# A change to a kernel

A Trainium2 kernel in raw Bass. Each change is traced through the code before it is run; then its result is given, and at the end why.

## The inputs

From the reference program:

~~~python
kernel_name = 'mk_decoder_preln_d1_seqx_r4_97a3f2'
~~~

The reference program's inputs, by name, type and shape:

~~~text
x: float32 [32, 112, 256]
ctx_1024: float32 [32, 375, 256]
L0_attn_wq: float32 [256, 8, 128]
L0_attn_wk: float32 [256, 8, 128]
L0_attn_wv: float32 [256, 8, 128]
L0_attn_wo: float32 [8, 128, 256]
L0_ffn_w1: float32 [1024, 256]
L0_ffn_b1: float32 [1024]
L0_ffn_w2: float32 [256, 1024]
L0_ffn_b2: float32 [256]
~~~

## The kernel

This version passes the check below. Parts that the changes do not touch are left out, as marked.

~~~python
from contextlib import ExitStack
from typing import Any, NamedTuple
import numpy as np
import concourse.bass as bass
from concourse import mybir
F32 = mybir.dt.float32
F16 = mybir.dt.float16
F32R = mybir.dt.float32r
BF16 = mybir.dt.bfloat16
I16 = mybir.dt.int16
I32 = mybir.dt.int32
ACT = mybir.ActivationFunctionType
ALU = mybir.AluOpType
AX_X = mybir.AxisListType.X
P = 128
BANK = 512
SLOTS = 4
UNROLL = 4
LN_EPS, RMS_EPS = 1e-5, 1e-6
QK_SCALE = 1.0 / 128.0
QK_LIFT = 32.0
GELU_C0 = float(np.sqrt(2.0 / np.pi))
GELU_C1 = GELU_C0 * 0.044715
ACT_FRAC, W_FRAC = 16.0, 64.0
Q_MIN, Q_MAX = -128.0, 127.0
ROTARY_BASE = 2500
W_PEAK = 2.0 ** -15
W_FLOOR = 1e-33
TURN = (1, 0, 2, 3)
V_DROP = 16.0
EXPONENT = 0x7F800000
class Batch(NamedTuple):
    off: int
    def plus(self, d):
        return Batch(self.off + d)
    def inside(self, total):
        return 0 <= self.off < total
    def has(self, d):
        return self.off >= d
    @property
    def at(self):
        return slice(self.off, self.off + 1)
def done(j):
    return j.off + 1
def landed_once(j):
    return 16 * (j.off + 1)
def landed(j):
    return 16 * (j.off // SLOTS) + 16
def is_first(j):
    return j.off == 0
def decoder_layer(nc, x, ctx_rows, ctx_cols, wq, wk, wv, wo, w1_cols, b1, w2_cols, b2, tables, out):
    B, T, M = x.shape
    S = ctx_rows.shape[1]
    _, H, D = wq.shape
    HD = H * D
    F = b1.shape[0]
    MC = M // P
    FC = F // P
    SC = 3
    SP = S // SC
    HH = H // 2
    HALF = D // 2
    VW = D + 1
    OH = BANK // VW
    assert S == SC * SP and D == P and HH * T <= BANK and SP <= P and B % SLOTS == 0 and T % 16 == 0
    with ExitStack() as stack:
        def sb(name, shape, dt=F32):
            return stack.enter_context(nc.sbuf_tensor(name, shape, dt))
        def sem(name):
            return stack.enter_context(nc.semaphore(name))
# ... lines 71 to 147 left out
        psum = stack.enter_context(nc.psum_tensor("psum", [P, 8, BANK], F32))
# ... lines 149 to 176 left out
        xn2_done, xn2T_ready, xn2T_copied, h_ready, h_squared, h_u_done = map(sem, ("xn2_done", "xn2T_ready", "xn2T_copied", "h_ready", "h_squared", "h_u_done"))
        tanh_done, g_done, ctxout_ready, x3_done, x3_stats_done, x3_rstd_done = map(sem, ("tanh_done", "g_done", "ctxout_ready", "x3_done", "x3_stats_done", "x3_rstd_done"))
        x3b_done, xq_int_done, xq_done, f0_ready, f1_ready, f0_int_done = map(sem, ("x3b_done", "xq_int_done", "xq_done", "f0_ready", "f1_ready", "f0_int_done"))
        f1_int_done, f0_q_done, f1_q_done, f2_ready, out_done, q_squared = map(sem, ("f1_int_done", "f0_q_done", "f1_q_done", "f2_ready", "out_done", "q_squared"))
# ... lines 181 to 201 left out
            def load_weights():
                sp.wait_ge(w_lo_done, 3 * MC)
                sp.dma_start(w1_raw, w1_cols).then_inc(w1_in, 16)
                sp.dma_start(w2_raw, w2_cols).then_inc(w2_in, 16)
            def load_ctxT(j):
                sp.dma_start(ctxT[:, j.off % 2], ctx_cols[j.at].rearrange("o (c p) s -> (o p) c s", p=P)).then_inc(
                    ctxT_landed[j.off % SLOTS], 16)
            def transpose_xq(j):
                sp.wait_ge(xq_done, done(j))
                sp.dma_start_transpose(xqT[:, :, :], xq[:, :]).then_inc(xqT_landed, 16)
            def load_x(j):
                if j.off < 2:
                    return
                if j.has(4):
                    sp.wait_ge(x2_done, done(j.plus(-4)))
                sp.dma_start(x_in[:, j.off % SLOTS, :], x[j.at].rearrange("o t m -> (o t) m")).then_inc(x_landed[j.off % SLOTS], 16)
            def transpose_k(j):
                sp.wait_ge(k_lo_done, done(j))
                sp.dma_start_transpose(qkT[:, 1], qk16[:, 1].rearrange("t l n -> t (l n)")).then_inc(kT_landed, 16)
            def store_out(j):
                if j.off >= B - 2:
                    sp.wait_ge(out_done, done(j))
                sp.dma_start(out[j.at].rearrange("o t m -> (o t) m"), y_out[:, j.off % SLOTS, :]).then_inc(out_stored[j.off % SLOTS], 16)
            def transpose_q(j):
                sp.wait_ge(q_lo_done, done(j))
                sp.dma_start_transpose(qkT[:, 0], qk16[:, 0].rearrange("t l n -> t (l n)")).then_inc(qT_landed, 16)
            def transpose_o(j):
                sp.wait_ge(o_lo_done, done(j))
                sp.dma_start_transpose(oT16[:, :, :], o16[:, :, :].rearrange("t l n -> t (l n)")).then_inc(oT_landed, 16)
            def load_ctx(j):
                sp.dma_start(ctx_in[:, j.off % 2], ctx_rows[j.at].rearrange("o (p c) m -> (o p) c m", c=SC)).then_inc(
                    ctx_landed[j.off % SLOTS], 16)
            def transpose_x(j):
                sp.wait_ge(xn_lo_done, done(j))
                if j.has(1):
                    sp.wait_ge(v1_ready, done(j.plus(-1)))
                sp.dma_start_transpose(xT16[:, :, :], xn16[:, :, :].rearrange("t l n -> t (l n)")).then_inc(xT_landed, 16)
            def body(i):
                a, c, d, e, g, i = (Batch(i + 3), Batch(i + 1), Batch(i - 0), Batch(i - 1), Batch(i - 3), Batch(i - 5))
                if e.inside(B):
                    load_ctxT(e)
                if g.inside(B):
                    transpose_xq(g)
                if a.inside(B):
                    load_x(a)
                if c.inside(B):
                    if c.off == 0:
                        load_weights()
                    transpose_k(c)
                if i.inside(B):
                    store_out(i)
                if c.inside(B):
                    transpose_q(c)
                if d.inside(B):
                    transpose_o(d)
                if e.inside(B):
                    load_ctx(e)
                if a.inside(B):
                    transpose_x(a)
# ... lines 261 to 273 left out
            def carry_wait():
                pool.tensor_tensor(pool_cell[:, :], pool_cell[:, :], pool_cell[:, :], ALU.mult)
            def root_weights():
                for n in TURN:
                    pool.wait_ge(w_sq_done, TURN.index(n) + 1)
                    pool.tensor_tensor(w_root[:, n:n + 1], w_sq[:, n:n + 1], nhalf[:, 0:1], ALU.pow).then_inc(w_root_done, 1)
            def variance_x(j):
                pool.wait_ge(x_stats_done, done(j))
                pool.tensor_tensor(ve[0][:, :], mv[0][:, 1:2], ln_eps[:, :], ALU.add).then_inc(x_var_done, 1)
            def add_b2(j):
                if j.has(1):
                    pool.wait_ge(out_done, done(j.plus(-1)))
                pool.tensor_tensor(x3b[:, :], x3[:, :], b2_rows[:, :], ALU.add).then_inc(x3b_done, 1)
            def root_x(j):
                pool.wait_ge(x_var_done, done(j))
                pool.tensor_tensor(rstd[0][:, :], ve[0][:, :], nhalf[0:T, 0:1], ALU.pow).then_inc(x_rstd_done, 1)
            def turn_k(j):
                pool.wait_ge(k_sin_done, done(j))
                pool.tensor_tensor(turn_c[:, 1, :], turn_c[:, 1, :], turn_s[:, 1, :], ALU.add).then_inc(k_turned, 1)
            def rms_root_k(j):
                pool.wait_ge(k_summed, done(j))
                if is_first(j):
                    pool.wait_ge(eps_done, TURN.index(1) + 1)
                pool.tensor_tensor(ms[:, 1, :], ss[:, 1, :], rms_eps[:, 1, :], ALU.add).then_inc(k_ms_done, 1)
                pool.wait_ge(k_ms_done, done(j))
                pool.tensor_tensor(rms[:, 1, :], ms[:, 1, :], nhalf[0:T, 0:H], ALU.pow).then_inc(k_rms_done, 1)
            def mask_later_keys(j):
                pool.wait_ge(exp_done, done(j))
                carry_wait()
                p = p_sb.rearrange("k (h t) -> k h t", h=H)
                pool.affine_select(out=p, in_=p, compare_op=ALU.is_ge, fill=0.0, base=0,
                                   pattern=[[0, H], [1, T]], channel_multiplier=-1).then_inc(p_done, 1)
            def root_x3(j):
                pool.wait_ge(x3_stats_done, done(j))
                pool.tensor_tensor(rstd[2][:, :], ve[2][:, :], nhalf[0:T, 0:1], ALU.pow).then_inc(x3_rstd_done, 1)
            def rms_root_q(j):
                pool.wait_ge(q_summed, done(j))
                if is_first(j):
                    pool.wait_ge(eps_done, TURN.index(0) + 1)
                pool.tensor_tensor(ms[:, 0, :], ss[:, 0, :], rms_eps[:, 0, :], ALU.add).then_inc(q_ms_done, 1)
                pool.wait_ge(q_ms_done, done(j))
                pool.tensor_tensor(rms[:, 0, :], ms[:, 0, :], nhalf[0:T, 0:H], ALU.pow).then_inc(q_rms_done, 1)
            def root_x2(j):
                pool.wait_ge(x2_stats_done, done(j))
                pool.tensor_tensor(ve[1][:, :], mv[1][:, 1:2], ln_eps[:, :], ALU.add).then_inc(x2_var_done, 1)
                pool.wait_ge(x2_var_done, done(j))
                pool.tensor_tensor(rstd[1][:, :], ve[1][:, :], nhalf[0:T, 0:1], ALU.pow).then_inc(x2_rstd_done, 1)
            def body(i):
                a, b, c, d, f, g = (Batch(i + 3), Batch(i + 2), Batch(i + 1), Batch(i - 0), Batch(i - 2), Batch(i - 3))
                if a.inside(B):
                    variance_x(a)
                if g.inside(B):
                    add_b2(g)
                if a.inside(B):
                    root_x(a)
                    if a.off == 0:
                        root_weights()
                if b.inside(B):
                    turn_k(b)
                    rms_root_k(b)
                if c.inside(B):
                    mask_later_keys(c)
                if f.inside(B):
                    root_x3(f)
                if b.inside(B):
                    rms_root_q(b)
                if d.inside(B):
                    root_x2(d)
# ... lines 342 to 344 left out
        def _(dve):
            def fixed(out_, in_):
                return dve.tensor_scalar(out_, in_, Q_MAX, Q_MIN, ALU.min, ALU.max)
            def heads(ap):
                return ap.rearrange("t (h d) -> t h d", h=H)
            def turn_cos(w, ps):
                return dve.tensor_tensor(turn_c[:, w, :].rearrange("t (b h d) -> t b h d", b=2, d=D),
                                         ps.rearrange("t b (h d) -> t b h d", d=D),
                                         cos_t[:, :].unsqueeze(1).unsqueeze(1).broadcast_to([T, 2, HH, D]), ALU.mult)
            def turn_sin(w, ps):
                halves = ps.rearrange("t b (h two f) -> t (b h) two f", two=2, f=HALF)[:, :, ::-1, :]
                table = sin_t[:, :].rearrange("t (two f) -> t two f", two=2).unsqueeze(1).broadcast_to([T, H, 2, HALF])
                return dve.tensor_tensor(turn_s[:, w, :].rearrange("t (h two f) -> t h two f", two=2, f=HALF), halves, table, ALU.mult)
            def bound_weights(n):
                dve.wait_ge(w_summed, TURN.index(n) + 1)
                dve.tensor_scalar(w_sq[:, n:n + 1], w_sum_ps[:, n:n + 1], W_FLOOR, None, ALU.max).then_inc(w_sq_done, 1)
            def lift_weights(n):
                dve.wait_ge(w_root_done, TURN.index(n) + 1)
                dve.tensor_scalar(w_lift[:, n:n + 1].bitcast(I32), w_root[:, n:n + 1].bitcast(I32), EXPONENT, None,
                                  ALU.bitwise_and).then_inc(w_lift_done, 1)
                dve.wait_ge(w_lift_done, TURN.index(n) + 1)
                lift = w_lift[0:T, n:n + 1]
                if n < 2:
                    if n == TURN[0]:
                        dve.wait_ge(const_done, 6)
                    dve.tensor_scalar(rms_eps[:, n, :], eps_0[:, :], lift, lift, ALU.mult, ALU.mult).then_inc(eps_done, 1)
            def split_projection(n):
                for c in range(MC):
                    dve.wait_ge(w_hi_done, TURN.index(n) * MC + c + 1)
                    dve.scalar_tensor_tensor(out=wqkv[:, 1, c, n, :], in0=w_raw[:, c, n, :], scalar=w_lift[:, n:n + 1],
                                             in1=wqkv[:, 0, c, n, :], op0=ALU.mult, op1=ALU.subtract).then_inc(w_lo_done, 1)
            def split_wo():
                dve.wait_ge(wo_done, 1)
                dve.scalar_tensor_tensor(out=wo16[:, 1, :, :], in0=wo_raw[:, :, :], scalar=w_lift[:, 3:4], in1=wo16[:, 0, :, :],
                                         op0=ALU.mult, op1=ALU.subtract).then_inc(wo_done, 1)
                dve.tensor_scalar(o_unit[:, :], w_lift[0:T, 2:3], w_lift[0:T, 3:4], 1.0 / V_DROP,
                                  ALU.mult, ALU.mult).then_inc(o_unit_done, 1)
                dve.wait_ge(o_unit_done, 1)
                dve.reciprocal(y_unit[:, :], o_unit[:, :]).then_inc(y_unit_done, 1)
            def prepare_projections():
                one, two, three = TURN[0:3]
                bound_weights(one)
                bound_weights(two)
                lift_weights(one)
                lift_weights(two)
                split_projection(one)
                bound_weights(three)
                lift_weights(three)
                split_projection(two)
                split_projection(three)
                dve.wait_ge(table_in, 32)
            def prepare_wo():
                bound_weights(3)
                lift_weights(3)
                split_wo()
            def clip_weights(n):
                dve.wait_ge(w_int_done, n + 1)
                dst = (w1T[:, :, :, :].rearrange("p m c f -> p (m c f)"), w2T[:, :, :].rearrange("p c m -> p (c m)"))[n]
                fixed(dst, (w1_int[:, :], w2_int[:, :])[n]).then_inc(w_q_done, 1)
            def fixed_biases():
                dve.wait_ge(b_in, 32)
                dve.tensor_scalar(b1_int[:, :], b1_raw[:, :], W_FRAC, None, ALU.mult).then_inc(b_int_done, 1)
                dve.tensor_scalar(b2_int[:, :], b2_raw[:, :], W_FRAC, None, ALU.mult).then_inc(b_int_done, 1)
                dve.wait_ge(b_int_done, 2)
                fixed(b1_clip[:, :], b1_int[:, :]).then_inc(b_clip_done, 1)
                fixed(b2_clip[:, :], b2_int[:, :]).then_inc(b_clip_done, 1)
                dve.wait_ge(b_clip_done, 2)
                dve.tensor_scalar(b1_col[:, :], b1_clip[:, :], ACT_FRAC / W_FRAC, None, ALU.mult).then_inc(b_done, 1)
                dve.tensor_scalar(b2_rows[:, :], b2_clip[:, :], 1.0 / W_FRAC, None, ALU.mult).then_inc(b_done, 1)
            def invert_sums(j):
                dve.wait_ge(o_ready, done(j))
                full = H // OH
                rest = H - full * OH
                for ps, hs, nb in ((o_ps[:, 0:full, :], slice(0, full * OH), full),
                                   (o_ps[:, full:full + 1, 0:rest * VW], slice(full * OH, H), 1)):
                    last = dve.reciprocal(rden[:, hs].rearrange("t (b h) -> t b h", b=nb).unsqueeze(3),
                                          ps.rearrange("t b (h e) -> t b h e", e=VW)[:, :, :, D:VW])
                last.then_inc(rden_done, 1)
            def stats_x2(j):
                dve.wait_ge(x2_done, done(j))
                dve.bn_stats(stat[1][:, :], x2[:, j.off % 2, :]).then_inc(x2_bn_done, 1)
                dve.wait_ge(x2_bn_done, done(j))
                dve.memset(wait_cell[:, 1:2], 0.0)
                dve.bn_aggr(mv[1][:, :], stat[1][:, :]).then_inc(x2_stats_done, 1)
            def split_q(j):
                dve.wait_ge(q_hi1_done, done(j))
                for h in range(H):
                    at = slice(h * D, (h + 1) * D)
                    last = dve.scalar_tensor_tensor(out=qk16[:, 0, 1, at], in0=turn_c[:, 0, at], scalar=rms[:, 0, h:h + 1],
                                                    in1=qk16[:, 0, 0, at], op0=ALU.mult, op1=ALU.subtract)
                last.then_inc(q_lo_done, 1)
            def normalise_x2(j):
                dve.wait_ge(x2_rstd_done, done(j))
                dve.tensor_scalar(xn2[:, :], x2[:, j.off % 2, :], mv[1][:, 0:1], rstd[1][:, 0:1], ALU.subtract, ALU.mult).then_inc(xn2_done, 1)
            def stats_x(j):
                dve.wait_ge(x_landed[j.off % SLOTS], landed(j))
                dve.bn_stats(stat[0][:, :], x_in[:, j.off % SLOTS, :]).then_inc(x_bn_done, 1)
                dve.wait_ge(x_bn_done, done(j))
                dve.memset(wait_cell[:, 0:1], 0.0)
                dve.bn_aggr(mv[0][:, :], stat[0][:, :]).then_inc(x_stats_done, 1)
            def residual_out(j):
                dve.wait_ge(f2_ready, done(j))
                if j.has(4):
                    dve.wait_ge(out_stored[(j.plus(-4)).off % SLOTS], landed(j.plus(-4)))
                if j.off == B - 1:
                    dve.wait_ge(x3b_done, done(j))
                dve.scalar_tensor_tensor(out=y_out[:, j.off % SLOTS, :], in0=f2_ps, scalar=1.0 / (ACT_FRAC * W_FRAC),
                                         in1=x3b[:, :], op0=ALU.mult, op1=ALU.add).then_inc(out_done, 1)
            def split_o(j):
                dve.wait_ge(o_hi_done, done(j))
                dve.tensor_tensor(o16[:, 1, :], on[:, :], o16[:, 0, :], ALU.subtract).then_inc(o_lo_done, 1)
            def turn_cos_k(j):
                dve.wait_ge(k_squared, done(j))
                turn_cos(1, k_ps).then_inc(k_cos_done, 1)
            def turn_sin_k(j):
                turn_sin(1, k_ps).then_inc(k_sin_done, 1)
            def residual_ctx(j):
                dve.wait_ge(ctxout_ready, done(j))
                if j.has(1):
                    dve.wait_ge(x3b_done, done(j.plus(-1)))
                dve.scalar_tensor_tensor(out=x3[:, :], in0=ctx_ps, scalar=0.5, in1=x2[:, j.off % 2, :], op0=ALU.mult, op1=ALU.add).then_inc(x3_done, 1)
            def sum_squares_k(j):
                dve.tensor_reduce(ss[:, 1, :], heads(sq[:, 1, :]), AX_X, ALU.add).then_inc(k_summed, 1)
            def turn_cos_q(j):
                dve.wait_ge(q_squared, done(j))
                if 1 <= j.off <= 4:
                    dve.wait_ge(q_lo_done, done(j.plus(-1)))
                turn_cos(0, q_ps).then_inc(q_cos_done, 1)
            def normalise_x(j):
                dve.wait_ge(x_rstd_done, done(j))
                dve.tensor_scalar(xn1[:, :], x_in[:, j.off % SLOTS, :], mv[0][:, 0:1], rstd[0][:, 0:1],
                                  ALU.subtract, ALU.mult).then_inc(xn_done, 1)
            def stats_x3(j):
                dve.wait_ge(x3_done, done(j))
                dve.bn_stats(stat[2][:, :], x3[:, :]).then_inc(x3_bn_done, 1)
                dve.wait_ge(x3_bn_done, done(j))
                dve.memset(wait_cell[:, 2:3], 0.0)
                dve.bn_aggr(mv[2][:, :], stat[2][:, :]).then_inc(x3_mv_done, 1)
                dve.wait_ge(x3_mv_done, done(j))
                dve.tensor_scalar(ve[2][:, :], mv[2][:, 1:2], LN_EPS, 1.0 / ACT_FRAC ** 2, ALU.add, ALU.mult).then_inc(x3_stats_done, 1)
            def gelu_inner(j):
                dve.wait_ge(h_squared, done(j))
                dve.scalar_tensor_tensor(out=h_t[:, :], in0=h_sq[:, :], scalar=GELU_C0, in1=h_ps, op0=ALU.add, op1=ALU.mult).then_inc(h_u_done, 1)
            def clip_hidden1(j):
                if j.off >= B - 2:
                    dve.wait_ge(f1_int_done, done(j))
                dve.tensor_scalar(f_q[:, 1 * FC // 2:2 * FC // 2, :].rearrange("p c t -> p (c t)"),
                                  f_int[:, 1 * FC // 2 * T:2 * FC // 2 * T], Q_MAX, None, ALU.min).then_inc(f1_q_done, 1)
            def split_xn(j):
                dve.wait_ge(xn_hi_done, done(j))
                dve.tensor_tensor(xn16[:, 1, :], xn1[:, :], xn16[:, 0, :], ALU.subtract).then_inc(xn_lo_done, 1)
            def sum_squares_q(j):
                dve.tensor_reduce(ss[:, 0, :], heads(sq[:, 0, :]), AX_X, ALU.add).then_inc(q_summed, 1)
            def turn_sin_q(j):
                turn_sin(0, q_ps).then_inc(q_sin_done, 1)
            def quantise_x3(j):
                dve.wait_ge(x3_rstd_done, done(j))
                dve.tensor_scalar(xq_int[:, :], x3[:, :], mv[2][:, 0:1], rstd[2][:, 0:1], ALU.subtract, ALU.mult).then_inc(xq_int_done, 1)
            def turn_q(j):
                dve.wait_ge(q_sin_done, done(j))
                dve.tensor_tensor(turn_c[:, 0, :], turn_c[:, 0, :], turn_s[:, 0, :], ALU.add).then_inc(q_turned, 1)
            def clip_hidden0(j):
                if j.off >= B - 4:
                    dve.wait_ge(f0_int_done, done(j))
                dve.tensor_scalar(f_q[:, 0 * FC // 2:1 * FC // 2, :].rearrange("p c t -> p (c t)"),
                                  f_int[:, 0 * FC // 2 * T:1 * FC // 2 * T], Q_MAX, None, ALU.min).then_inc(f0_q_done, 1)
            def clip_x3(j):
                dve.wait_ge(xq_int_done, done(j))
                fixed(xq[:, :], xq_int[:, :]).then_inc(xq_done, 1)
            def gelu_outer(j):
                dve.wait_ge(tanh_done, done(j))
                dve.scalar_tensor_tensor(out=g[:, :], in0=h_t[:, :], scalar=1.0, in1=h_ps, op0=ALU.add, op1=ALU.mult).then_inc(g_done, 1)
            def residual_attention(j):
                dve.wait_ge(y0_added, done(j))
                if is_first(j):
                    dve.wait_ge(y_unit_done, 1)
                dve.scalar_tensor_tensor(out=x2[:, j.off % 2, :], in0=y_ps, scalar=y_unit[:, 0:1], in1=x_in[:, j.off % SLOTS, :],
                                         op0=ALU.mult, op1=ALU.add).then_inc(x2_done, 1)
            def split_k(j):
                dve.wait_ge(k_hi0_done, done(j))
                dve.tensor_tensor(qk16[:, 1, 1, :], kn[:, :], qk16[:, 1, 0, :], ALU.subtract).then_inc(k_lo_done, 1)
            def body(i):
                b, c, d, e, f, g, h, i = (Batch(i + 2), Batch(i + 1), Batch(i - 0), Batch(i - 1), Batch(i - 2), Batch(i - 3), Batch(i - 4), Batch(i - 5))
                if e.inside(B):
                    invert_sums(e)
                if f.inside(B):
                    stats_x2(f)
                if d.inside(B):
                    split_q(d)
                    if d.off == 0:
                        clip_weights(0)
                        clip_weights(1)
                        fixed_biases()
                if f.inside(B):
                    normalise_x2(f)
                if b.inside(B):
                    stats_x(b)
                if i.inside(B):
                    residual_out(i)
                if e.inside(B):
                    split_o(e)
                if c.inside(B):
                    if c.off == 0:
                        prepare_wo()
                    turn_cos_k(c)
                    turn_sin_k(c)
                if g.inside(B):
                    residual_ctx(g)
                if c.inside(B):
                    sum_squares_k(c)
                    turn_cos_q(c)
                if b.inside(B):
                    normalise_x(b)
                if g.inside(B):
                    stats_x3(g)
                if f.inside(B):
                    gelu_inner(f)
                if h.inside(B):
                    clip_hidden1(h)
                if b.inside(B):
                    split_xn(b)
                    if b.off == 0:
                        prepare_projections()
                if c.inside(B):
                    sum_squares_q(c)
                    turn_sin_q(c)
                if g.inside(B):
                    quantise_x3(g)
                if c.inside(B):
                    turn_q(c)
                if h.inside(B):
                    clip_hidden0(h)
                if g.inside(B):
                    clip_x3(g)
                if f.inside(B):
                    gelu_outer(f)
                if e.inside(B):
                    residual_attention(e)
                if c.inside(B):
                    split_k(c)
            for i in range(-3, B + 5):
                body(i)
        @block.scalar
        def _(act):
            def copy(dst, src):
                return act.activation(dst, src, ACT.Copy)
            def square_projection(n):
                for c in range(MC):
                    act.wait_ge(qkv_in[n * MC + c], 16)
                    act.activation(wqkv[:, 0, c, n, :].bitcast(BF16), w_raw[:, c, n, :], ACT.Square, scale=W_PEAK,
                                   accum_out=w_sum[:, n, c:c + 1]).then_inc(w_squared, 1)
            def round_projection(n):
                for c in range(MC):
                    act.wait_ge(w_lift_done, TURN.index(n) + 1)
                    act.activation(wqkv[:, 0, c, n, :], w_raw[:, c, n, :], ACT.Copy, scale=w_lift[:, n:n + 1]).then_inc(w_hi_done, 1)
            def prepare_projections():
                one, two, three = TURN[0:3]
                square_projection(one)
                square_projection(two)
                round_projection(one)
                square_projection(three)
                round_projection(two)
                round_projection(three)
            def prepare_wo():
                act.wait_ge(wo_in, 16)
                for c in range(MC):
                    act.activation(wo16[:, 0, c * HH:(c + 1) * HH, :].bitcast(BF16), wo_raw[:, c * HH:(c + 1) * HH, :], ACT.Square,
                                   scale=W_PEAK, accum_out=w_sum[:, 3, c:c + 1]).then_inc(w_squared, 1)
                act.wait_ge(w_lift_done, 4)
                act.activation(wo16[:, 0, :, :], wo_raw[:, :, :], ACT.Copy, scale=w_lift[:, 3:4]).then_inc(wo_done, 1)
            def round_weights(n):
                act.wait_ge((w1_in, w2_in)[n], 16)
                act.activation((w1_int[:, :], w2_int[:, :])[n], (w1_raw, w2_raw)[n], ACT.Copy, scale=W_FRAC).then_inc(w_int_done, 1)
            def square_h(j):
                act.wait_ge(h_ready, done(j))
                act.activation(h_sq[:, :], h_ps, ACT.Square, scale=GELU_C1 ** 0.5).then_inc(h_squared, 1)
            def relu0(j):
                if j.off >= B - 2:
                    act.wait_ge(f0_ready, done(j))
                if is_first(j):
                    act.wait_ge(b_done, 2)
                for c in range(0 * FC // 2, 1 * FC // 2):
                    last = act.activation(f_int[:, c * T:(c + 1) * T], f0_ps[:, (c % (FC // 2)) * T:(c % (FC // 2) + 1) * T],
                                          ACT.Relu, bias=b1_col[:, c:c + 1], scale=1.0 / W_FRAC)
                last.then_inc(f0_int_done, 1)
            def round_xn(j):
                act.wait_ge(xn_done, done(j))
                copy(xn16[:, 0, :], xn1[:, :]).then_inc(xn_hi_done, 1)
            def softmax_exp(j):
                act.wait_ge(s_ready, done(j))
                act.activation(p_sb[:, :].rearrange("k (b n) -> k b n", b=2), s_ps, ACT.Exp, scale=QK_SCALE / QK_LIFT ** 2).then_inc(exp_done, 1)
            def tanh_h(j):
                act.wait_ge(h_u_done, done(j))
                act.activation(h_t[:, :], h_t[:, :], ACT.Tanh).then_inc(tanh_done, 1)
            def scale_k1(j):
                act.wait_ge(k_rms_done, done(j))
                for h in range(1 * HH, 2 * HH):
                    last = act.activation(kn[:, h * D:(h + 1) * D], turn_c[:, 1, h * D:(h + 1) * D],
                                          ACT.Copy, scale=rms[:, 1, h:h + 1])
                last.then_inc(k_normed1, 1)
            def scale_k0(j):
                for h in range(0 * HH, 1 * HH):
                    last = act.activation(kn[:, h * D:(h + 1) * D], turn_c[:, 1, h * D:(h + 1) * D],
                                          ACT.Copy, scale=rms[:, 1, h:h + 1])
                last.then_inc(k_normed0, 1)
            def round_k0(j):
                act.wait_ge(k_normed0, done(j))
                copy(qk16[:, 1, 0, :], kn[:, :]).then_inc(k_hi0_done, 1)
            def round_q0(j):
                act.wait_ge(q_turned, done(j))
                act.wait_ge(q_rms_done, done(j))
                for h in range(0 * HH, 1 * HH):
                    last = act.activation(qk16[:, 0, 0, h * D:(h + 1) * D], turn_c[:, 0, h * D:(h + 1) * D],
                                          ACT.Copy, scale=rms[:, 0, h:h + 1])
                last.then_inc(q_hi0_done, 1)
            def round_q1(j):
                for h in range(1 * HH, 2 * HH):
                    last = act.activation(qk16[:, 0, 0, h * D:(h + 1) * D], turn_c[:, 0, h * D:(h + 1) * D],
                                          ACT.Copy, scale=rms[:, 0, h:h + 1])
                last.then_inc(q_hi1_done, 1)
            def normalise_o1(j):
                act.wait_ge(rden_done, done(j))
                for h in range(1 * HH, 2 * HH):
                    last = act.activation(on[:, h * D:(h + 1) * D], o_ps[:, h // OH, (h % OH) * VW:(h % OH) * VW + D],
                                          ACT.Copy, scale=rden[:, h:h + 1])
                last.then_inc(o1_normed, 1)
            def normalise_o0(j):
                for h in range(0 * HH, 1 * HH):
                    last = act.activation(on[:, h * D:(h + 1) * D], o_ps[:, h // OH, (h % OH) * VW:(h % OH) * VW + D],
                                          ACT.Copy, scale=rden[:, h:h + 1])
                last.then_inc(o0_normed, 1)
            def round_o(j):
                act.wait_ge(o0_normed, done(j))
                copy(o16[:, 0, :], on[:, :]).then_inc(o_hi_done, 1)
            def square_k(j):
                act.wait_ge(k_ready, done(j))
                act.activation(sq[:, 1, :].rearrange("t (b n) -> t b n", b=2), k_ps, ACT.Square,
                               scale=1.0 / (D ** 0.5 * QK_LIFT)).then_inc(k_squared, 1)
            def copy_v1(j):
                copy(v_sb[:, 1 * HH:2 * HH, 0:D], v1_ps.rearrange("t (h d) -> t h d", d=D)).then_inc(v1_copied, 1)
            def copy_v0(j):
                copy(v_sb[:, 0 * HH:1 * HH, 0:D], v0_ps.rearrange("t (h d) -> t h d", d=D)).then_inc(v0_copied, 1)
            def square_q(j):
                act.wait_ge(q_ready, done(j))
                act.activation(sq[:, 0, :].rearrange("t (b n) -> t b n", b=2), q_ps, ACT.Square,
                               scale=1.0 / (D ** 0.5 * QK_LIFT)).then_inc(q_squared, 1)
            def copy_xn2T(j):
                act.wait_ge(xn2T_ready, done(j))
                copy(xn2T[:, :, :].rearrange("p c t -> p (c t)"), xn2T_ps).then_inc(xn2T_copied, 1)
            def relu1(j):
                act.wait_ge(f1_ready, done(j))
                if is_first(j):
                    act.wait_ge(b_done, 2)
                for c in range(1 * FC // 2, 2 * FC // 2):
                    last = act.activation(f_int[:, c * T:(c + 1) * T], f1_ps[:, (c % (FC // 2)) * T:(c % (FC // 2) + 1) * T],
                                          ACT.Relu, bias=b1_col[:, c:c + 1], scale=1.0 / W_FRAC)
                last.then_inc(f1_int_done, 1)
            def body(i):
                c, d, e, f, g, h, i = (Batch(i + 1), Batch(i - 0), Batch(i - 1), Batch(i - 2), Batch(i - 3), Batch(i - 4), Batch(i - 5))
                if g.inside(B):
                    square_h(g)
                if i.inside(B):
                    relu0(i)
                if c.inside(B):
                    round_xn(c)
                    if c.off == 0:
                        prepare_projections()
                if e.inside(B):
                    softmax_exp(e)
                if g.inside(B):
                    tanh_h(g)
                if d.inside(B):
                    scale_k1(d)
                    scale_k0(d)
                    round_k0(d)
                    round_q0(d)
                    round_q1(d)
                if e.inside(B):
                    normalise_o1(e)
                    normalise_o0(e)
                    round_o(e)
                if c.inside(B):
                    if c.off == 0:
                        prepare_wo()
                    square_k(c)
                if d.inside(B):
                    copy_v1(d)
                    copy_v0(d)
                    if d.off == 0:
                        round_weights(0)
                        round_weights(1)
                if c.inside(B):
                    square_q(c)
                if f.inside(B):
                    copy_xn2T(f)
                if h.inside(B):
                    relu1(h)
            for i in range(-3, B + 5):
                body(i)
        @block.tensor
        def _(pe):
            def sum_weights(n):
                turn = TURN.index(n)
                if turn == 0:
                    pe.wait_ge(const_done, 6)
                else:
                    pe.wait_ge(w_sq_done, turn)
                pe.wait_ge(w_squared, (turn + 1) * MC)
                for c in range(MC):
                    last = pe.matmul(w_sum_ps[:, n:n + 1], ones_pp[:, :], w_sum[:, n, c:c + 1], start=c == 0, stop=c == MC - 1)
                last.then_inc(w_summed, 1)
            def project(w, n, dst, j):
                for c in range(MC):
                    if is_first(j):
                        pe.wait_ge(w_lo_done, TURN.index(w) * MC + c + 1)
                    cols = slice(n * BANK, (n + 1) * BANK)
                    hi, lo = xT16[:, c, :], xT16[:, MC + c, :]
                    pe.matmul(dst, hi, wqkv[:, 0, c, w, cols], start=c == 0, stop=False)
                    pe.matmul(dst, hi, wqkv[:, 1, c, w, cols], start=False, stop=False)
                    last = pe.matmul(dst, lo, wqkv[:, 0, c, w, cols], start=False, stop=c == MC - 1)
                return last
            def project_out(heads, j, first, last):
                if is_first(j):
                    pe.wait_ge(wo_done, 2)
                for h in heads:
                    pe.matmul(y_ps, oT16[:, h, :], wo16[:, 0, h, :], start=first and h == heads[0], stop=False)
                    pe.matmul(y_ps, oT16[:, h, :], wo16[:, 1, h, :], start=False, stop=False)
                    product = pe.matmul(y_ps, oT16[:, H + h, :], wo16[:, 0, h, :], start=False, stop=last and h == heads[-1])
                return product
            def transpose_rows(dst, src):
                for c in range(MC):
                    last = pe.transpose(dst[:, c * T:(c + 1) * T], src[:, c * P:(c + 1) * P], ident[0:T, 0:T])
                return last
            def out_units(j):
                if j.plus(2).inside(B):
                    pe.wait_ge(g_done, done(j.plus(2)))
                if j.off >= B - 2:
                    pe.wait_ge(f0_q_done, done(j))
                for c in range(FC):
                    last = pe.matmul(f2_ps, f_q[:, c, :], w2T[:, c, :], start=c == 0, stop=c == FC - 1)
                last.then_inc(f2_ready, 1)
            def project_k(j):
                pe.wait_ge(xT_landed, landed_once(j))
                if j.has(3):
                    pe.wait_ge(x2_done, done(j.plus(-3)))
                project(1, 0, k_ps[:, 0, :], j)
                project(1, 1, k_ps[:, 1, :], j).then_inc(k_ready, 1)
            def project_q(j):
                if j.has(2):
                    pe.wait_ge(o0_normed, done(j.plus(-2)))
                if j.off == 1:
                    pe.wait_ge(q_sin_done, done(j.plus(-1)))
                project(0, 0, q_ps[:, 0, :], j)
                project(0, 1, q_ps[:, 1, :], j).then_inc(q_ready, 1)
            def ctx_out(j):
                pe.wait_ge(ctx_landed[j.off % SLOTS], landed(j))
                if j.plus(3).inside(B):
                    pe.wait_ge(v1_copied, done(j.plus(3)))
                for c in range(SC):
                    last = pe.matmul(ctx_ps, g[:, c * T:(c + 1) * T], ctx_in[:, j.off % 2, c, :], start=c == 0, stop=c == SC - 1)
                last.then_inc(ctxout_ready, 1)
            def transpose_xn2(j):
                if j.has(3):
                    pe.wait_ge(out_done, done(j.plus(-3)))
                if j.off < 3:
                    pe.wait_ge(xn2_done, done(j))
                if is_first(j):
                    pe.wait_ge(ident_in, 16)
                transpose_rows(xn2T_ps, xn2).then_inc(xn2T_ready, 1)
            def hidden_units1(j):
                pe.wait_ge(xqT_landed, landed_once(j))
                if j.plus(4).inside(B):
                    pe.wait_ge(v0_copied, done(j.plus(4)))
                if is_first(j):
                    pe.wait_ge(w_q_done, 2)
                for c in range(1 * FC // 2, 2 * FC // 2):
                    for m in range(MC):
                        last = pe.matmul(f1_ps[:, (c % (FC // 2)) * T:(c % (FC // 2) + 1) * T], w1T[:, m, c, :], xqT[:, m, :],
                                         start=m == 0, stop=m == MC - 1)
                last.then_inc(f1_ready, 1)
            def hidden_units0(j):
                if j.off == 28:
                    pe.wait_ge(o0_normed, done(j.plus(3)))
                if is_first(j):
                    pe.wait_ge(w_q_done, 2)
                for c in range(0 * FC // 2, 1 * FC // 2):
                    for m in range(MC):
                        last = pe.matmul(f0_ps[:, (c % (FC // 2)) * T:(c % (FC // 2) + 1) * T], w1T[:, m, c, :], xqT[:, m, :],
                                         start=m == 0, stop=m == MC - 1)
                last.then_inc(f0_ready, 1)
            def ctx_hidden(j):
                pe.wait_ge(xn2T_copied, done(j))
                pe.wait_ge(ctxT_landed[j.off % SLOTS], landed(j))
                for c in range(SC):
                    for m in range(MC):
                        last = pe.matmul(h_ps[:, c * T:(c + 1) * T], ctxT[:, j.off % 2, m, c * SP:(c + 1) * SP], xn2T[:, m, :],
                                         start=m == 0, stop=m == MC - 1)
                last.then_inc(h_ready, 1)
            def scores(j):
                pe.wait_ge(qT_landed, landed_once(j))
                pe.wait_ge(kT_landed, landed_once(j))
                if j.plus(1).inside(B):
                    pe.wait_ge(k_sin_done, done(j.plus(1)))
                for h in range(H):
                    dst = s_ps[:, h // HH, (h % HH) * T:(h % HH + 1) * T]
                    q_hi, q_lo, k_hi, k_lo = qkT[:, 0, h, :], qkT[:, 0, H + h, :], qkT[:, 1, h, :], qkT[:, 1, H + h, :]
                    pe.matmul(dst, k_hi, q_hi, start=True, stop=False)
                    pe.matmul(dst, k_hi, q_lo, start=False, stop=False)
                    last = pe.matmul(dst, k_lo, q_hi, start=False, stop=True)
                last.then_inc(s_ready, 1)
            def project_v0(j):
                if j.has(5):
                    pe.wait_ge(f1_int_done, done(j.plus(-5)))
                if 1 <= j.off <= 2:
                    pe.wait_ge(v0_copied, done(j.plus(-1)))
                project(2, 0, v0_ps, j).then_inc(v0_ready, 1)
            def project_v1(j):
                if j.has(4):
                    pe.wait_ge(x3_done, done(j.plus(-4)))
                project(2, 1, v1_ps, j).then_inc(v1_ready, 1)
            def project_out1(j):
                pe.wait_ge(oT_landed, landed_once(j))
                if j.plus(1).inside(B):
                    pe.wait_ge(exp_done, done(j.plus(1)))
                project_out(range(2, 4), j, first=True, last=False).then_inc(y1_added, 1)
            def project_out3(j):
                project_out(range(6, 8), j, first=False, last=False).then_inc(y_ready, 1)
            def project_out2(j):
                project_out(range(4, 6), j, first=False, last=False).then_inc(y2_added, 1)
            def project_out0(j):
                project_out(range(0, 2), j, first=False, last=True).then_inc(y0_added, 1)
            def weigh_values(j):
                pe.wait_ge(p_done, done(j))
                if j.plus(1).inside(B):
                    pe.wait_ge(q_sin_done, done(j.plus(1)))
                for h in range(H):
                    at = (h % OH) * VW
                    last = pe.matmul(o_ps[:, h // OH, at:at + VW], p_sb[:, h * T:(h + 1) * T], v_sb[:, h, :],
                                     start=h % OH == 0, stop=h % OH == OH - 1 or h == H - 1, skip_group_check=True)
                last.then_inc(o_ready, 1)
            def body(i):
                a, b, c, d, e, f, g = (Batch(i + 3), Batch(i + 2), Batch(i + 1), Batch(i - 0), Batch(i - 1), Batch(i - 2), Batch(i - 3))
                if g.inside(B):
                    out_units(g)
                if a.inside(B):
                    if a.off == 0:
                        sum_weights(1)
                        sum_weights(0)
                        sum_weights(2)
                    project_k(a)
                    if a.off == 0:
                        sum_weights(3)
                    project_q(a)
                if e.inside(B):
                    ctx_out(e)
                if d.inside(B):
                    if d.off == 0:
                        pe.wait_ge(w_sq_done, 4)
                    transpose_xn2(d)
                if f.inside(B):
                    hidden_units1(f)
                    hidden_units0(f)
                if d.inside(B):
                    ctx_hidden(d)
                if b.inside(B):
                    scores(b)
                if a.inside(B):
                    project_v0(a)
                    project_v1(a)
                if c.inside(B):
                    project_out1(c)
                    project_out3(c)
                    project_out2(c)
                    project_out0(c)
                if b.inside(B):
                    weigh_values(b)
            for i in range(-3, B + 5):
                body(i)
def tables_of(T, D):
    half = D // 2
    freqs = np.power(np.float32(ROTARY_BASE), -np.arange(half, dtype=np.float32) / np.float32(half)).astype(np.float32)
    rad = (np.arange(T, dtype=np.float32)[:, None] * freqs[None, :]).astype(np.float32)
    cos, sin = np.cos(rad), np.sin(rad)
    rows = np.zeros((P + 2 * T, P), np.float32)
    rows[0:P] = np.eye(P, dtype=np.float32)
    rows[P:P + T] = np.concatenate([cos, cos], axis=1)
    rows[P + T:] = np.concatenate([-sin, sin], axis=1)
    return rows
def columns_of(ctx_1024, w1, w2):
    B, S, M = ctx_1024.shape
    F = w1.shape[0]
    ctx_cols = ctx_1024.reshape(B, S // 3, 3, M).transpose(0, 3, 2, 1).reshape(B, M, S)
    w1_cols = w1.reshape(P, F // P, M // P, P).transpose(3, 2, 1, 0).reshape(P, F * M // P)
    w2_cols = w2.reshape(M, P, F // P).transpose(1, 2, 0).reshape(P, F * M // P)
    return ctx_cols, w1_cols, w2_cols
def kernel(x, ctx_1024, L0_attn_wq, L0_attn_wk, L0_attn_wv, L0_attn_wo, L0_ffn_w1, L0_ffn_b1, L0_ffn_w2, L0_ffn_b2):
    from concourse import bacc
    from concourse.bass_utils import run_bass_kernel_spmd
    nc = bacc.Bacc("TRN2", target_bir_lowering=False, num_devices=1)
    ctx_cols, w1_cols, w2_cols = columns_of(np.asarray(ctx_1024), np.asarray(L0_ffn_w1), np.asarray(L0_ffn_w2))
    given = {"x": x, "ctx_rows": ctx_1024, "ctx_cols": ctx_cols, "wq": L0_attn_wq, "wk": L0_attn_wk, "wv": L0_attn_wv, "wo": L0_attn_wo,
             "w1": w1_cols, "b1": L0_ffn_b1, "w2": w2_cols, "b2": L0_ffn_b2,
             "tables": tables_of(x.shape[1], L0_attn_wq.shape[2])}
    arrays = {f"in_{n}": np.ascontiguousarray(a) for n, a in given.items()}
    args = [nc.dram_tensor(n, a.shape, mybir.dt.from_np(a.dtype), kind="ExternalInput").ap() for n, a in arrays.items()]
    out = nc.dram_tensor("out_y", x.shape, F32, kind="ExternalOutput").ap()
    decoder_layer(nc, *args, out)
    result = run_bass_kernel_spmd(nc, [arrays], core_ids=[0])
    return result.results[0]["out_y"]
~~~

## The check

Each version is built for the chip and then run in the instruction-level simulator with its race detector on. The run must end, and the outputs must be finite and agree with the reference within bounds. A version can fail by a data race, a semaphore race, a deadlock, NaN or inf, wrong values, a read of memory that it has not written, or a refusal by the build. The simulator fills memory that was never written with NaN and refuses most reads of bytes that still belong to an earlier tile.

## Change 1, to the kernel above

~~~diff
--- before.py
+++ after.py
@@ -884,6 +884,9 @@
                 last.then_inc(o_ready, 1)
             def body(i):
                 a, b, c, d, e, f, g = (Batch(i + 3), Batch(i + 2), Batch(i + 1), Batch(i - 0), Batch(i - 1), Batch(i - 2), Batch(i - 3))
+                last_ctx = e.off == B - 1
+                if last_ctx:
+                    ctx_out(e)
                 if g.inside(B):
                     out_units(g)
                 if a.inside(B):
@@ -895,7 +898,7 @@
                     if a.off == 0:
                         sum_weights(3)
                     project_q(a)
-                if e.inside(B):
+                if e.inside(B) and not last_ctx:
                     ctx_out(e)
                 if d.inside(B):
                     if d.off == 0:
@@ -911,12 +914,15 @@
                 if a.inside(B):
                     project_v0(a)
                     project_v1(a)
+                last_values = b.off == B - 1
                 if c.inside(B):
                     project_out1(c)
                     project_out3(c)
+                    if last_values:
+                        weigh_values(b)
                     project_out2(c)
                     project_out0(c)
-                if b.inside(B):
+                if b.inside(B) and not last_values:
                     weigh_values(b)
             for i in range(-3, B + 5):
                 body(i)
~~~

### Trace

1. The diff, hunk by hunk.
 - Hunk 1 adds `last_ctx = e.off == B - 1` and calls `ctx_out(e)` at the top of the body, before `out_units(g)`. It touches g, ctx_in, ctx_ps, ctx_landed and ctxout_ready.
 - Hunk 2 guards the old `ctx_out(e)` with `not last_ctx`.
 - Hunk 3 puts `weigh_values(b)` for b = B-1 between `project_out3(c)` and `project_out2(c)`. It touches o_ps, p_sb, v_sb, p_done, o_ready and the open group in y_ps.
 - Hunk 3 also guards the old `weigh_values(b)` with `not last_values`.

2. Call counts. `e` is `Batch(i - 1)`, so `last_ctx` holds only at i = B, where `ctx_out(B-1)` runs once. `b` is `Batch(i + 2)`, so `last_values` holds only at i = B-3. There c = B-2 is inside B, so `weigh_values(B-1)` also runs once. The totals of ctxout_ready and o_ready are unchanged.

3. Hunk 3: are its inputs ready? `weigh_values` keeps `pe.wait_ge(p_done, done(j))`, here B. p_done follows exp_done(B-1). On ScalarE, `softmax_exp(B-1)` is at act i = B, while `copy_v1(B-1)` and `copy_v0(B-1)` are at act i = B-1. That queue is strict FIFO by the Trainium skill's PSUM page, and the copies stand well ahead of it.

4. Hunk 3: is o_ps free? The readers of o_ps for B-2 are `invert_sums` and `normalise_o1/o0`. `project_out1(B-2)` waits `oT_landed` for B-2. That transpose waited o_lo_done, which follows o_hi_done, which follows `act.wait_ge(o0_normed, ...)`. Those readers are finished before the moved matmuls.

5. Hunk 3: could it hang? p_done(B-1) needs exp_done(B-1), for which `project_out1(B-2)` already waits. On Pool, `mask_later_keys(B-1)` is at i = B-2, behind `add_b2(B-5)`, which waits out_done(B-6). On VectorE that comes at i = B-1, after `residual_attention(B-3)`, whose y0_added was issued at PE i = B-4, and after `invert_sums(B-2)`, whose o_ready came at PE i = B-4. f2_ready(B-6) comes from `out_units` at PE i = B-3, also earlier. None needs y0_added(B-2), so no cycle shows.

6. Hunk 3: does it damage the open y_ps group? A start matmul clears the bits of its own bank × quadrants, by the PSUM page of the Trainium skill. Damage needs o_ps and y_ps to share a bank. The bank map is left out; the printed waits pair o_ps with q_ps (`project_q` waits o0_normed) and y_ps with k_ps (`project_k` waits x2_done). That does not point to sharing, but it stays unproven.

7. Hunk 1: which wait protects the read of g? `ctx_out(j)` reads `g[:, c * T:(c + 1) * T]`, and its own waits are only ctx_landed and, if j+3 is inside, v1_copied. For j = B-1 the latter is skipped. g_done is awaited only in `out_units`: `pe.wait_ge(g_done, done(j.plus(2)))`. At i = B, g.off = B-3, so that wait is for done(B-1) = B. It used to precede `ctx_out(B-1)` and now follows it.

8. Does something earlier on PE imply g_done ≥ B? At i = B-1, `out_units(B-4)` waits g_done ≥ B-1 only. Then come `ctx_out(B-2)`, `transpose_xn2(B-1)`, `hidden_units1(B-3)`, `hidden_units0(B-3)` and `ctx_hidden(B-1)`; scores, projections and values are outside B. The last of these produces h_ready(B-1), the very input of `square_h(B-1)`, then `gelu_inner`, `tanh_h` and `gelu_outer(B-1)`. No PE wait on that chain stands before the moved call.

9. Could ctx_landed carry the order? SP issues `load_ctx(B-1)` at i = B, after `transpose_xq(B-3)` waited xq_done ≥ B-2. `store_out(B-5)` has no wait (B-5 < B-2). On VectorE `clip_x3(B-3)` is at i = B, while `gelu_outer(B-1)` writes g at i = B+1. So the DMA's semaphore says nothing about g for B-1.

10. Consequence: PE reads g through `ctx_out(B-1)` while VectorE writes it in `gelu_outer(B-1)`, with no wait between. In fact the PE can read just after issuing `ctx_hidden(B-1)`, several instructions before g is rewritten, and would take batch B-2's values. The run does not stop: ctxout_ready is raised early and `out_units(B-3)` still gets g_done later. Stale g would also make the last batch wrong, but the unordered pair is met first by the race detector.

11. Weighing. Hunk 3 closes on p_done and oT_landed, apart from the unseen bank map. Hunk 1 steps over the sole g_done wait that covered batch B-1, on every schedule. The forecast is a data race on g between the TensorE read and the VectorE write, with wrong values ranked behind it.

Verdict before the run: it fails with a data race (chance of passing: 3 in 100).

### Result

The version failed with a data race.

~~~text
PsumBankConflict: PSUM bank conflict (core 0): PE WRITE(psum) and the earlier DVE READ(psum) both use PSUM bank 7, partitions 0-31, and nothing orders them: the earlier instruction is DVE instruction #1315 and engine PE is only synchronized with DVE instructions through #1314.
Prior Instruction I-3554 : DVE TensorScalarPtr wait:S[x3b_done]>=30 out=[dt.float32@x3_set:[[256, 112], [1, 256]]] in=[dt.float32@psum_set+3584:[[4096, 112], [1, 256]], 0.5, dt.float32@x2_set:[[512, 112], [1, 256]]] op0=AluOpType.mult reverse0=False op1=AluOpType.add reverse1=False apply_transpose=False is_tensor_scalar_addr=False is_scalar_tensor_tensor=True is_tensor_tensor_scan=False negate_second_output=False  update:S[x3_done]++1
Current Instruction I-10126 :  PE Matmult wait:S[ctx_landed3]>=128 out=[dt.float32@psum_set+3584:[[4096, 112], [1, 256]]] in=[dt.float32@ctx_in_set+768:[[1536, 125], [1, 256]], dt.float32@g_set:[[336, 125], [1, 112]]] start_tensor_calc=True stop_tensor_calc=False tile_size=(128, 128) tile_position=(0, 0) 
~~~

## Trying a fix

The message names ctx_ps, not g. The DVE read waits x3b_done>=30, so it is `residual_ctx(30)`, instruction #1315. The PE write waits ctx_landed3>=128, which is `landed(31)`, so it is `ctx_out(31)`; B is 32. At PE i = 32 the old order ran `out_units(29)` first, whose wait is g_done >= 32. On VectorE, `residual_ctx(30)` precedes `gelu_outer(31)` in the body at i = 33, so that count also covered bank 7. Calling `ctx_out(e)` at the top removed this cover, and left the g race of step 7 open as well. A repair must order the moved call after both. A wait on x3_done would free bank 7 but leave g unwritten; g_done >= 32 before the moved call supplies both.

~~~diff
--- before.py
+++ after.py
@@ -887,4 +887,5 @@
                 last_ctx = e.off == B - 1
                 if last_ctx:
+                    pe.wait_ge(g_done, done(e))
                     ctx_out(e)
                 if g.inside(B):
~~~

The added wait counts `gelu_outer(31)`, which follows `residual_ctx(30)` in VectorE order, so g is written and bank 7 is read out. It is the count that `out_units(29)` already awaited at this point, hence no new cycle there. ctx_landed for batch 31 needs xq_done of 29, not f2_ready of 29. VectorE still awaits f2_ready of 29 before `residual_ctx(31)`. The remaining risk is a fault of the moved `weigh_values` in left-out lines. Chance of passing: 90 in 100.

The patched version passed the check.

The run confirms that the one added wait clears the reported conflict and that both moved calls pass together; the patched version was not run on a chip. It cures the fault: the wait counts the write of `g`, which no message named, and by queue order it also covers the read of bank 7. `ctx_out(31)` still goes before `out_units(29)`, but it gives up starting before g_done reaches 32. No run tested the moved `weigh_values(b)` alone.

## Why change 1 failed

The rule is the PSUM page's and the message's: two engines on one bank and quadrant must be ordered. Before the change, the `g_done` wait at the head of `out_units(g)` did this for the last batch. With it stepped over, the latest PE wait on VectorE is in `transpose_xn2(31)`, for `out_done` of batch 28, and `residual_out(28)` directly precedes `residual_ctx(30)`.

A chip could be harmed: if the two accesses overlap in time, that raises an error and corrupts reads there, and the matmuls can overwrite batch 30's result or read old `g` (not run).

The trace in hindsight. The forecast of a data race was right. Step 7 decided it: the skipped `g_done` wait is the real cause. The reported pair is another one.

Step 10 is false in "the unordered pair is met first by the race detector", said of `g`: the first pair is the write of `ctx_ps` against VectorE's read in `residual_ctx(30)`. Step 11 repeats it with "a data race on g". Step 1 listed `ctx_ps`, but its previous reader was never traced. The hazard on `g` is real by the code; the message does not name it.

Step 6 rested on left-out lines. The patched version keeps the moved `weigh_values`, which settles that doubt and step 5's for the simulator only.

To carry over. When an instruction moves ahead of another block's wait, list everything that wait covered through the producer's queue order: the input to be read, and also the previous reader of the PSUM bank to be overwritten.
